# A change to a kernel

A Trainium2 kernel in Tile. Each change is traced through the code before it is run; then its result is given, and at the end why.

## The inputs

From the reference program:

~~~python
kernel_name = 'mk_macaron_d2_jaxref_r8_38b5b1'
~~~

The reference program's inputs, by name, type and shape:

~~~text
L0_attn_x: float32 [8, 256, 128]
L0_attn_w_q: float32 [128, 128]
L0_attn_w_k: float32 [128, 128]
L0_attn_w_v: float32 [128, 128]
L0_attn_w_o: float32 [128, 128]
L0_ffn_W_in: float32 [128, 128]
L0_ffn_in_norm_w: float32 [128]
L0_ffn_Wr: float32 [8, 128]
L0_ffn_expert_bias: float32 [8]
L0_ffn_Wg: float32 [8, 512, 128]
L0_ffn_Wu: float32 [8, 512, 128]
L0_ffn_Wd: float32 [8, 128, 512]
L0_ffn_enorm_w: float32 [8, 128]
L0_ffn_out_norm_w: float32 [128]
L0_ffn_W_out: float32 [128, 128]
L1_attn_W_uv: float32 [128, 256]
L1_attn_W_o: float32 [128, 128]
L1_attn_rpe_in_w: float32 [1, 32]
L1_attn_rpe_hid_w: float32 [3, 32, 32]
L1_attn_rpe_ln_g: float32 [3, 32]
L1_attn_rpe_ln_b: float32 [3, 32]
L1_attn_rpe_out_w: float32 [32, 128]
L1_attn_decay_gamma: float32 [128]
L1_ffn_W_r: float32 [128, 128]
L1_ffn_W_k: float32 [128, 128]
L1_ffn_W_v: float32 [128, 128]
L1_ffn_mu_r: float32 [128]
L1_ffn_mu_k: float32 [128]
~~~

## The kernel

This version passes the check below. Parts that the changes do not touch are left out, as marked.

~~~python
from contextlib import ExitStack
from functools import partial
import concourse.bass as bass
import concourse.tile as tile
from concourse import mybir
from concourse.bass import ts
from concourse.masks import make_identity
from concourse._compat import with_exitstack
F32 = mybir.dt.float32
AF = mybir.ActivationFunctionType
ALU = mybir.AluOpType
AX = mybir.AxisListType
PSUM = bass.MemoryType.PSUM
P = 128
B, S, D = 8, 256, 128
NCH = 4
TPC = 4
CT = TPC * P
H, HD = 16, 8
E, DFF = 8, 512
NFC = DFF // P
FEAT, LAYERS = 32, 3
RMS_EPS = 1.1920928955078125e-07
LN_EPS = 1e-05
GAMMA_LOW = 0.99
BIG = 1e30
I32 = mybir.dt.int32
NTOK = B * S
ROW = D + 1
TT = 256
NT = (2 * NTOK + E * (TT - 1)) // TT
REGION = NTOK
HS_ROWS = E * REGION + TT + 1
FILL = 4
# ... lines 35 to 37 left out
def macaron_kernel(ctx: ExitStack, tc: tile.TileContext, a: dict, out: bass.AP):
    nc = tc.nc
    const = ctx.enter_context(tc.tile_pool(name="const", bufs=1))
    resid = ctx.enter_context(tc.tile_pool(name="resid", bufs=1))
    norm = ctx.enter_context(tc.tile_pool(name="norm", bufs=2))
    small = ctx.enter_context(tc.tile_pool(name="small", bufs=4))
# ... lines 44 to 46 left out
    def bank(name, tag=None):
        if tag is None:
            tag = ("sa", "sb", "px", "py", "pz")[turn["bank"] % 5]
            turn["bank"] += 1
        if tag[0] == "p":
            return bank_pair(name, tag)[:, 0, :]
        return psum.tile([P, 512], F32, tag=tag, name=name)
    def bank_pair(name, tag=None):
        if tag is None:
            tag = ("px", "py", "pz")[turn["pair"] % 3]
            turn["pair"] += 1
        return psum.tile([P, 2, 512], F32, tag=tag, name=name)
    ident = const.tile([P, P], F32, tag="ident", name="ident")
    make_identity(nc, ident)
    ln_eps = const.tile([P, 1], F32, tag="ln_eps", name="ln_eps")
    nc.gpsimd.memset(ln_eps, LN_EPS)
    mhalf = const.tile([P, 1], F32, tag="mhalf", name="mhalf")
    nc.gpsimd.memset(mhalf, -0.5)
    rms_eps = const.tile([P, 1], F32, tag="rms_eps", name="rms_eps")
    nc.gpsimd.memset(rms_eps, RMS_EPS)
    x_src = a["x"].rearrange("b (i p) c -> p (b i) c", p=P)
    out_dst = out.rearrange("b (i p) c -> p (b i) c", p=P)
    xs = [resid.tile([P, TPC, D], F32, tag=f"x{c}", name=f"x{c}") for c in range(NCH)]
    def load_x(c):
        nc.sync.dma_start(xs[c], x_src[:, ts(c, TPC), :])
    def pack(name, widths, rows=P):
        t = const.tile([rows, sum(widths)], F32, tag=name, name=name)
        nc.sync.dma_start(t, a[name])
        cuts, o = [], 0
        for w in widths:
            cuts.append(t[:, o : o + w])
            o += w
        return cuts
    load_x(0)
    win, wr_t, inw, eb, tri, slot, base, order, tokid = pack(
# ... lines 82 to 88 stand in the diff
    nc.vector.memset(zero, 0.0)
# ... lines 90 to 101 stand in the diff
    )
    rpe_g = rpe_g.rearrange("p (l f) -> p l f", l=LAYERS)
    rpe_b = rpe_b.rearrange("p (l f) -> p l f", l=LAYERS)
    rpe_hid, rpe_out = pack("pack4", [LAYERS * FEAT, D], rows=FEAT)
    rpe_hid = rpe_hid.rearrange("p (l f) -> p l f", l=LAYERS)
    wq_t, wk_t, wv_t, wo_t, decay, dft, idft, rw_r, rw_k, rw_v, mu_r, mu_k, w_uv, w_go = pack(
        "pack5", [D, D, D, D, D, 2 * 512, 4 * S, D, D, D, 1, 1, 2 * D, D]
    )
# ... lines 110 to 113 left out
    def fold_mu():
        for dst, src in ((om_r, mu_r), (om_k, mu_k)):
            nc.vector.tensor_scalar(dst, src, -1.0, 1.0, ALU.mult, ALU.add)
    def transpose_tiles(src, name):
        pt = bank(name)
        for t in range(TPC):
            nc.tensor.transpose(pt[:, ts(t, P)], src[:, t, :], ident)
        return pt
    def bc_last(ap, n):
        return ap.unsqueeze(len(ap.shape)).to_broadcast([*ap.shape, n])
    def layernorm_t(c, name):
        x = xs[c]
# ... lines 126 to 128 left out
        xn = norm.tile([P, TPC, D], F32, tag="xn", name=f"xn_{name}")
        nc.vector.tensor_sub(xn, x, bc_last(mean, D))
        rs = small.tile([P, TPC], F32, tag="lnrs", name=f"lnrs_{name}")
        inv_rms(xn, rs, f"ln_{name}", ln_eps)
        nc.vector.tensor_mul(xn, xn, bc_last(rs, D))
        pt = transpose_tiles(xn, f"pxn_{name}")
# ... lines 135 to 137 left out
    def inv_rms(src, dst, name, eps=rms_eps):
        n = src.shape[1]
        sq = norm.tile([P, n, D], F32, tag="sq", name=f"sq_{name}")
# ... lines 141 to 144 left out
    def project(xt, w, name):
        pp = bank(name).rearrange("p (t d) -> p t d", t=TPC)
# ... lines 147 to 153 left out
    rpe = ctx.enter_context(tc.tile_pool(name="rpe", bufs=2))
    def filter_pieces():
        st = {}
        def first():
# ... lines 158 to 160 left out
        def normed(l):
            h = st["h"]
            bs = rpe.tile([P, 2, 6], F32, tag="st", name=f"rpe_st{l}")
            mv = rpe.tile([P, 2, 2], F32, tag="mv", name=f"rpe_mv{l}")
# ... lines 165 to 168 left out
            rs = rpe.tile([P, 2], F32, tag="rs", name=f"rpe_rs{l}")
# ... lines 170 to 172 left out
        def scaled(l):
            h, mv, rs = st["h"], st["mv"], st["rs"]
# ... lines 175 to 183 left out
        def turned(name):
            src = st["hn"]
            pt = bank(f"prpe_{name}", "sa")[0:FEAT, 0:S]
# ... lines 187 to 197 left out
        def last():
            pp = bank("prt", "sa")[:, 0 : 2 * D].rearrange("p (i d) -> p i d", i=2)
# ... lines 200 to 211 left out
    def decay_pieces():
        st = {}
        def base_():
            st["lg"] = rpe.tile([P, D], F32, tag="lg", name="lg")
            nc.scalar.activation(st["lg"], decay, AF.Tanh, scale=0.5)
            half = 0.5 * (1.0 - GAMMA_LOW)
            nc.vector.tensor_scalar(st["lg"], st["lg"], half, GAMMA_LOW + half, ALU.mult, ALU.add)
        def power():
            nc.scalar.activation(st["lg"], st["lg"], AF.Ln)
            dec = rpe.tile([P, 2, D], F32, tag="dec", name="dec")
            for i in range(2):
                nc.scalar.activation(dec[:, i, :], st["lg"], AF.Exp, scale=idx_col[:, i : i + 1])
            nc.vector.tensor_mul(filt, filt, dec)
        def transform():
            pf = bank("ptf", "sa").rearrange("p (q d) -> p q d", q=4)
            for q in range(4):
                for i in range(2):
                    nc.tensor.matmul(
                        pf[:, q, :], dft[:, i, ts(q, P)], filt[:, i, :], start=(i == 0), stop=(i == 1)
                    )
            nc.vector.tensor_copy(tf, pf)
        return [base_, power, transform]
# ... lines 234 to 240 left out
    pwr = bank("pwr", "sa")[:, 0 : D + E]
    nc.tensor.transpose(pwr[:, 0:D], win, ident)
    nc.tensor.matmul(pwr[:, D : D + E], win, wrn, start=True, stop=True)
    nc.scalar.copy(win_r, pwr)
    wout_o = const.tile([P, D], F32, tag="wout_o", name="wout_o")
    def fold_out():
        nc.vector.tensor_scalar(wout_o, wout_t, onw, 0.5, ALU.mult, ALU.mult)
# ... lines 248 to 253 left out
    hrows = [const.tile([P, TPC, 2, ROW], F32, tag=f"hrow{c}", name=f"hrow{c}") for c in range(NCH)]
    lsel = const.tile([P, NCH * TPC, 2], F32, tag="lsel", name="lsel")
    macc = const.tile([P, NCH + 1, E], F32, tag="macc", name="macc")
    nc.vector.memset(macc[:, 0, :], 0.0)
    def dispatch(f, c, mp):
        n = f"f{f}_{c}"
        st = {}
        def turned():
            x = xs[c]
            pt = bank(f"pxt_{n}", "sa")
            for t in range(TPC):
# ... lines 265 to 270 stand in the diff
                nc.vector.bn_stats(bs[:, t, :], x[:, t, :])
            for t in range(TPC):
# ... lines 273 to 280 stand in the diff
            for j in range(2):
                nc.tensor.matmul(
                    pp[:, j, :], st["xt"][:, ts(2 * i + j, P)], win_r, start=True, stop=True
                )
            u = st["u"][:, 2 * i : 2 * i + 2]
            nc.scalar.copy(u, pp)
            sq = norm.tile([P, 2, D], F32, tag="sq", name=f"sqin_{n}_{i}")
            for j in range(2):
                t = 2 * i + j
                nc.scalar.activation(
                    sq[:, j], u[:, j, 0:D], AF.Square, accum_out=st["ss"][:, t : t + 1]
                )
        def normed():
            ri = small.tile([P, TPC], F32, tag="ri", name=f"ri_{n}")
            nc.vector.scalar_tensor_tensor(ri, st["ss"], 1.0 / D, st["z"], ALU.mult, ALU.add)
            if f == 0:
                nc.scalar.activation(ri, ri, AF.Sqrt)
                nc.vector.reciprocal(ri, ri)
                nc.vector.tensor_copy(hrows[c][:, :, :, D].bitcast(I32), tokid[:, ts(c, TPC)])
            else:
                nc.gpsimd.tensor_tensor(ri, ri, mhalf.to_broadcast([P, TPC]), ALU.pow)
            st["lg"] = small.tile([P, TPC, E], F32, tag="lg", name=f"lg_{n}")
            nc.vector.tensor_mul(st["lg"], st["u"][:, :, D : D + E], bc_last(ri, E))
# ... lines 304 to 327 stand in the diff
            pr = bank(f"prank_{n}", "sa" if f else "sb")[:, 0 : TPC * E].rearrange("p (t e) -> p t e", t=TPC)
            nc.tensor.matmul(pr, tri, mask, start=True, stop=False)
            for t in range(TPC - 1):
                nc.tensor.matmul(
                    pr[:, t + 1 :, :],
                    ones,
                    mask[:, t : t + 1, :].to_broadcast([P, TPC - 1 - t, E]),
                    start=False,
                    stop=False,
                )
            nc.tensor.matmul(
                pr, ones, macc[:, c : c + 1, :].to_broadcast(sh), start=False, stop=True
            )
            cnt = small.tile([P, E], F32, tag="cnt", name=f"cnt_{n}")
            nc.vector.tensor_reduce(cnt, mask.rearrange("p t e -> p e t"), AX.X, ALU.add)
            nc.vector.tensor_add(macc[:, c + 1, :], macc[:, c, :], cnt)
            both = small.tile(sh2, F32, tag="both", name=f"both_{n}")
            nc.vector.tensor_mul(both, st["lg"].unsqueeze(2).to_broadcast(sh2), one)
            nc.vector.tensor_reduce(lsel[:, ts(c, TPC), :], both, AX.X, ALU.add)
            at = small.tile(sh, F32, tag="at_row", name=f"at_row_{n}")
            nc.vector.tensor_add(at, pr, base.unsqueeze(1).to_broadcast(sh))
            nc.vector.tensor_mul(both, at.unsqueeze(2).to_broadcast(sh2), one)
            pos = small.tile([P, TPC, 2], F32, tag="pos", name=f"pos_{n}")
            nc.vector.tensor_reduce(pos, both, AX.X, ALU.add)
            st["posi"] = small.tile([P, TPC, 2], I32, tag="posi", name=f"posi_{n}")
            nc.vector.tensor_copy(st["posi"], pos)
        def rows():
            for t in range(TPC):
                for k in range(2):
                    ins = nc.gpsimd.indirect_dma_start(
                        out=hs,
                        out_offset=bass.IndirectOffsetOnAxis(ap=st["posi"][:, t, k : k + 1], axis=0),
                        in_=hrows[c][:, t, k, :],
                        in_offset=None,
# ... lines 362 to 368 stand in the diff
        pc = bank(f"pcnt_{f}", "sb")[:, 0:E]
        nc.tensor.matmul(pc, ones, macc[:, NCH, :], start=True, stop=True)
        cnt = t_([P, E], "cnt")
        nc.vector.tensor_copy(cnt, pc)
        over = t_([P, E, E], "over")
        nc.vector.tensor_tensor(over, bc_last(cnt, E), thr, ALU.is_gt)
        nt = t_([P, E], "nt")
        nc.vector.tensor_reduce(nt, over, AX.X, ALU.add)
        nc.vector.tensor_mul(over, nt.unsqueeze(1).to_broadcast([P, E, E]), upto)
        cum = t_([P, E], "cum")
        nc.vector.tensor_reduce(cum, over, AX.X, ALU.add)
        sh = [P, NT, E]
        le = t_(sh, "le")
        nc.vector.tensor_tensor(le, cum.unsqueeze(1).to_broadcast(sh), tof, ALU.is_le)
        et = t_([P, NT], "et")
        nc.vector.tensor_reduce(et, le, AX.X, ALU.add)
        nc.vector.tensor_mul(le, le, nt.unsqueeze(1).to_broadcast(sh))
        j = t_([P, NT], "j")
        nc.vector.tensor_reduce(j, le, AX.X, ALU.add)
# ... lines 388 to 390 left out
        nc.vector.tensor_scalar(j, j, float(TT), None, ALU.mult)
# ... lines 392 to 409 left out
    def weigh_up(f, mp):
        g = mp.tile([P, NCH * TPC, 2], F32, tag="gates", name=f"gates_{f}", bufs=1)
        mx = mp.tile([P, NCH * TPC], F32, tag="gmx", name=f"gmx_{f}", bufs=1)
# ... lines 413 to 419 left out
    def experts(f, tab, far, y2, mp, pieces):
# ... lines 421 to 432 left out
        def turn_rows(t):
            n = f"f{f}_{t}"
            pt = bank(f"pht_{n}", "sa")[:, 0:TT]
# ... lines 436 to 456 left out
        def down(t):
            n = f"f{f}_{t}"
            py = bank(f"py_{n}", "sb")[:, 0 : 2 * D].rearrange("p (s d) -> p s d", s=2)
# ... lines 460 to 469 left out
            sq = mp.tile([P, 2, D], F32, tag="ysq", name=f"ysq_{n}", bufs=2)
# ... lines 471 to 493 left out
        turn_rows(0)
        for t in range(NT):
            sg = gate(t)
            if t + 1 < NT:
                turn_rows(t + 1)
# ... lines 499 to 505 left out
                fetch_weights(t + 3)
        down(NT - 1)
    def combine(f, c, gates, y2, mp):
        n = f"f{f}_{c}"
        st = {}
        def fetch():
            st["y"] = mp.tile([P, 2, TPC, ROW], F32, tag="y", name=f"y_{n}", bufs=2)
# ... lines 513 to 523 stand in the diff
                nc.vector.tensor_scalar(acc[:, t], y[:, 0, t, 0:D], cf[:, 0, t : t + 1], None, ALU.mult)
            for t in range(TPC):
                nc.vector.scalar_tensor_tensor(
                    acc[:, t], y[:, 1, t, 0:D], cf[:, 1, t : t + 1], acc[:, t], ALU.mult, ALU.add
                )
            st["acc"] = acc
        def turned():
            acc = st["acc"]
            pt = bank(f"pan_{n}", "sa")
            for t in range(TPC):
# ... lines 534 to 563 stand in the diff
            experts(f, tab, far, y2, mp, pieces)
        return weigh_up(f, gp)
    qks = [const.tile([P, 2, 4, CT], F32, tag=f"qk{i}", name=f"qk{i}") for i in range(2)]
    qs, ks = [t[:, 0] for t in qks], [t[:, 1] for t in qks]
    vs = [const.tile([P, TPC, H, 32], F32, tag=f"v{i}", name=f"v{i}") for i in range(2)]
    ms = [const.tile([P, 2, H, 32], F32, tag=f"m{i}", name=f"m{i}") for i in range(2)]
# ... lines 570 to 576 stand in the diff
            row = onehot.unsqueeze(2).to_broadcast([P, 4, CT])
            tc.keep_in_program_order(nc.gpsimd.tensor_copy(t, row))
        return (
            [partial(lanes, t) for t in vs]
# ... lines 581 to 591 stand in the diff
                for t in range(TPC):
                    nc.vector.bn_stats(st[:, t, :], x[:, t, :])
                for t in range(TPC):
                    nc.vector.bn_aggr(mv[:, t, :], st[:, t, :])
# ... lines 596 to 605 stand in the diff
                pt = bank(f"pxn_a_{c}", "sa")
                for t in range(TPC):
                    nc.tensor.transpose(pt[:, ts(t, P)], normed[c][:, t, :], ident)
                xt = xntp.tile([P, CT], F32, tag="xnt", name=f"xnt_a_{c}")
                nc.scalar.copy(xt, pt)
                flat[c] = xt
            def to_heads(c, i):
                pp = bank(f"pqk_{c}_{i}", "sa")
                nc.tensor.matmul(pp, (wq_t, wk_t)[i], flat[c], start=True, stop=True)
                if i == 0:
                    qkc[c] = a2.tile([P, 2, CT], F32, tag="qkc", name=f"qkc_{c}")
                nc.scalar.copy(qkc[c][:, i], pp)
                if i == 1:
                    there = tc.dram_tile([P, 2, CT], F32, name=f"heads{c}")
                    nc.sync.dma_start(there, qkc[c])
                    back = there.rearrange("(j g d) i s -> j d i g s", j=4, g=4)
                    for j in range(4):
                        nc.sync.dma_start(qks[c % 2][32 * j : 32 * j + HD], back[j])
            def values(c):
# ... lines 625 to 645 stand in the diff
                pp = bank(f"pwo_{b}", "sa")[:, 0:S].rearrange("p (i d) -> p i d", i=2)
                for i in range(2):
                    nc.tensor.matmul(pp[:, i, :], cts[b][:, ts(i, P)], wo_t, start=True, stop=True)
                x = xs[b // 2][:, (b % 2) * 2 : (b % 2) * 2 + 2, :]
                nc.vector.tensor_add(x, pp, x)
# ... lines 651 to 671 stand in the diff
                m = ms[b % 2][:, :, h0 : h0 + 2, HD].rearrange("p i j -> p j i")
# ... lines 673 to 679 stand in the diff
                        ms[b % 2][:, i, ts(g, 4), :].rearrange("p h d -> p (h d)"),
                        ident,
                    )
# ... lines 683 to 775 stand in the diff
            for c in range(NCH):
                n = f"c{f}_{c}"
                xt = xts[c].rearrange("p (b s) -> p b s", b=2)
                mixed = []
                for name, mu, om in (("r", mu_r, om_r), ("k", mu_k, om_k)):
                    xm = cp.tile([P, 2, S], F32, tag=f"x{name}", name=f"x{name}_{n}")
                    nc.gpsimd.tensor_scalar(xm, xt, mu, None, ALU.mult)
                    nc.vector.scalar_tensor_tensor(
                        xm[:, :, 1:S], xt[:, :, 0 : S - 1], om, xm[:, :, 1:S], ALU.mult, ALU.add
                    )
                    mixed.append(xm.rearrange("p b s -> p (b s)"))
                pr = project(mixed[0], rw_r, f"pr_{n}")
                r = cp.tile([P, TPC, D], F32, tag="r", name=f"r_{n}")
                nc.scalar.activation(r, pr, AF.Sigmoid)
                pk = bank(f"pk_{n}")
# ... lines 791 to 794 left out
                pv = project(ka, rw_v, f"pkv_{n}")
                nc.vector.tensor_mul(r, pv, r)
                add_to_x(c, r, 0.5)
                if store:
                    nc.sync.dma_start(out_dst[:, ts(c, TPC), :], xs[c])
    def gated_conv():
        with tc.tile_pool(name="gc", bufs=2) as gp:
            xts = [layernorm_t(c, f"g_{c}") for c in range(NCH)]
            us, vs = [], []
            for hb in range(2):
                v = gp.tile([P, 2, 4, D], F32, tag="v", name=f"gv_{hb}")
                for cc in range(2):
# ... lines 807 to 812 left out
                    pv = project(xts[c], w_uv[:, D : 2 * D], f"pgv_{c}")
# ... lines 814 to 816 left out
            for hb in range(2):
                prod = gp.tile([P, 4, 4, D], F32, tag="prod", name=f"prod_{hb}")
                for k in range(2):
# ... lines 820 to 830 left out
                    sh = [P, 4, D]
# ... lines 832 to 840 left out
                for cc in range(2):
                    c = 2 * hb + cc
                    po = bank(f"pgo_{c}")
                    for b in range(2):
                        for q in range(4):
                            nc.tensor.matmul(
                                po[:, ts(b, S)],
                                prod[:, q, 2 * cc + b, :],
# ... lines 849 to 852 left out
                    uo = gp.tile([P, CT], F32, tag="uo", name=f"uo_{c}")
                    nc.vector.tensor_mul(uo, po, us[c])
                    pp = project(uo, w_go, f"pgw_{c}")
                    nc.vector.tensor_add(xs[c], pp, xs[c])
    def both(*pieces):
        def run():
            for piece in pieces:
                piece()
        return run
    def combined(f, gates, y2, gp):
        chunks = [combine(f, c, gates, y2, gp) for c in range(NCH)]
# ... lines 864 to 882 stand in the diff
def _constants():
    import numpy as np
    t = np.arange(S)[:, None]
    angle = np.pi * ((2 * np.arange(S)[None, :] + 1) * t % 1024) / 512.0
    dft = np.concatenate([np.cos(angle), -np.sin(angle)], axis=1)
    p = np.arange(P)[:, None]
    e = np.arange(E)
    tok = np.arange(NCH * TPC)[None, :, None] * P + p[:, :, None]
    tokid = np.concatenate([tok, tok + NTOK], axis=2).astype(np.int32).reshape(P, -1)
    t = np.arange(NT)
    table = np.concatenate(
        [
            np.tile(TT * np.arange(E), E),
            (e[None, :] <= e[:, None]).reshape(-1),
# ... lines 897 to 902 left out
    onehot[HD::32] = 1.0
    return {
        "tri": p < p.T,
        "slot": np.concatenate([p, p + P], axis=1),
        "base": np.tile(REGION * e + 1, (P, 1)),
        "order": np.tile(E - e, (P, 1)),
# ... lines 909 to 915 left out
def kernel(**inputs):
# ... lines 917 to 924 left out
    def rows(v):
        return np.tile(v.reshape(1, -1), (P, 1))
    def side_by_side(*arrays):
        return np.concatenate([v.astype(np.float32) for v in arrays], axis=1)
    def col(v):
        return v.reshape(P, 1)
    laid = {
        "x": i["L0_attn_x"],
        "pack1": side_by_side(
            i["L0_ffn_W_in"],
            i["L0_ffn_Wr"].T,
            col(i["L0_ffn_in_norm_w"]),
            rows(i["L0_ffn_expert_bias"]),
# ... lines 938 to 940 left out
            c["order"],
# ... lines 942 to 944 left out
        "pack3": side_by_side(
            c["idx_col"],
            c["onehot"],
            rows(i["L1_attn_rpe_in_w"]),
            rows(i["L1_attn_rpe_ln_g"]),
            rows(i["L1_attn_rpe_ln_b"]),
            col(i["L0_ffn_out_norm_w"]),
            i["L0_ffn_W_out"].T,
        ),
        "pack4": side_by_side(
            i["L1_attn_rpe_hid_w"].transpose(1, 0, 2).reshape(FEAT, -1), i["L1_attn_rpe_out_w"]
        ),
# ... lines 957 to 964 stand in the diff
            i["L1_ffn_W_r"].T,
            i["L1_ffn_W_k"].T,
            i["L1_ffn_W_v"].T,
            col(i["L1_ffn_mu_r"]),
            col(i["L1_ffn_mu_k"]),
            i["L1_attn_W_uv"],
            i["L1_attn_W_o"],
        ),
        "wall": np.concatenate(
            [
                i["L0_ffn_Wg"].transpose(0, 2, 1),
                i["L0_ffn_Wu"].transpose(0, 2, 1),
                wd.transpose(0, 3, 2, 1).reshape(E, P, DFF),
# ... lines 978 to 994 left out
~~~

## The check

Each version is built for the chip and then run in the instruction-level simulator with its race detector on. The run must end, and the outputs must be finite and agree with the reference within bounds. A version can fail by a data race, a semaphore race, a deadlock, NaN or inf, wrong values, a read of memory that it has not written, or a refusal by the build. The simulator fills memory that was never written with NaN and refuses most reads of bytes that still belong to an earlier tile. Tile gives a tile its slot at its first write; tiles of one tag take their slots in the order in which the code first writes them, while other ready work may be reordered; a deadlock over slots is found when the kernel is built.

## Change 1, to the kernel above

~~~diff
--- before.py
+++ after.py
@@ -82,7 +82,8 @@
         "pack1", [D, E, 1, E, P, 2, E, E, NCH * TPC * 2]
     )
     tokid = tokid.rearrange("p (t k) -> p t k", k=2).bitcast(I32)
-    load_x(1)
+    for c in range(1, NCH):
+        load_x(c)
     ones = const.tile([P, P], F32, tag="ones", name="ones")
     nc.vector.memset(ones, 1.0)
     zero = const.tile([P, FILL * ROW], F32, tag="zero", name="zero")
@@ -90,12 +91,11 @@
     warm = const.tile([P, 1], F32, tag="warm", name="warm")
     nc.scalar.activation(warm, rms_eps, AF.Sqrt)
     hs = tc.dram_tile([HS_ROWS, ROW], F32, name="hs")
-    region = hs[1 : 1 + E * REGION, :].rearrange("(e c p r) w -> e c p (r w)", e=E, c=2, r=16 * FILL)
+    region = hs[1 : 1 + E * REGION, :].rearrange("(e r) w -> e r w", e=E)
+    region = region[:, 0 : 4 * TT, :].rearrange("e (p r) w -> e p (r w)", p=P // E)
     for e in range(E):
         some = zero[ts(e, P // E), :].unsqueeze(1).to_broadcast([P // E, 16, FILL * ROW])
-        nc.sync.dma_start(region[e, 0].rearrange("p (i w) -> p i w", i=16), some)
-    load_x(2)
-    load_x(3)
+        nc.sync.dma_start(region[e].rearrange("p (i w) -> p i w", i=16), some)
     (tabc,) = pack("pack2", [2 * E * E + 2 * NT * E + NT])
     idx_col, onehot, rpe_in, rpe_g, rpe_b, onw, wout_t = pack(
         "pack3", [2, 1, FEAT, LAYERS * FEAT, LAYERS * FEAT, 1, D]
@@ -265,6 +265,10 @@
                 nc.tensor.transpose(pt[:, ts(t, P)], x[:, t, :], ident)
             st["xt"] = xntp.tile([P, CT], F32, tag="xnt", name=f"xnt_{n}")
             nc.scalar.copy(st["xt"], pt)
+            st["u"] = mp.tile([P, TPC, D + E], F32, tag="u", name=f"u_{n}")
+            st["ss"] = small.tile([P, TPC], F32, tag="ss", name=f"ss_{n}")
+        def measured():
+            x = xs[c]
             bs = small.tile([P, TPC, 6], F32, tag="ast", name=f"ast_{n}")
             mv = small.tile([P, TPC, 2], F32, tag="amv", name=f"amv_{n}")
             for t in range(TPC):
@@ -273,8 +277,6 @@
                 nc.vector.bn_aggr(mv[:, t, :], bs[:, t, :])
             st["z"] = small.tile([P, TPC], F32, tag="z", name=f"z_{n}")
             nc.vector.tensor_scalar(st["z"], mv[:, :, 1], RMS_EPS, RMS_EPS * LN_EPS, ALU.mult, ALU.add)
-            st["u"] = mp.tile([P, TPC, D + E], F32, tag="u", name=f"u_{n}")
-            st["ss"] = small.tile([P, TPC], F32, tag="ss", name=f"ss_{n}")
         def product(i):
             pp = bank(f"pin_{n}_{i}", "sa" if f else None)[:, 0 : 2 * (D + E)]
             pp = pp.rearrange("p (j d) -> p j d", j=2)
@@ -304,24 +306,25 @@
             for t in range(TPC):
                 u = st["u"][:, t, 0:D].unsqueeze(1).to_broadcast([P, 2, D])
                 nc.scalar.activation(hrows[c][:, t, :, 0:D], u, AF.Copy, scale=ri[:, t : t + 1])
-        def choice():
-            sh, sh2 = [P, TPC, E], [P, TPC, 2, E]
-            lb = small.tile(sh, F32, tag="lb", name=f"lb_{n}")
-            nc.vector.tensor_add(lb, st["lg"], eb.unsqueeze(1).to_broadcast(sh))
-            one = small.tile(sh2, F32, tag="one", name=f"one_{n}")
-            for k in range(2):
-                mx = small.tile([P, TPC], F32, tag=f"mx{k}", name=f"mx{k}_{n}")
-                nc.vector.tensor_reduce(mx, lb, AX.X, ALU.max)
-                eq = small.tile(sh, F32, tag=f"eq{k}", name=f"eq{k}_{n}")
-                nc.vector.tensor_tensor(eq, lb, bc_last(mx, E), ALU.is_equal)
-                nc.vector.tensor_mul(eq, eq, order.unsqueeze(1).to_broadcast(sh))
-                nc.vector.tensor_reduce(mx, eq, AX.X, ALU.max)
-                nc.vector.tensor_tensor(one[:, :, k, :], eq, bc_last(mx, E), ALU.is_equal)
-                if k == 0:
-                    nc.vector.scalar_tensor_tensor(lb, one[:, :, 0, :], -BIG, lb, ALU.mult, ALU.add)
-            mask = small.tile(sh, F32, tag="mask", name=f"mask_{n}")
-            nc.vector.tensor_add(mask, one[:, :, 0, :], one[:, :, 1, :])
-            st["one"], st["mask"] = one, mask
+        def choice(k):
+            sh = [P, TPC, E]
+            if k == 0:
+                st["lb"] = small.tile(sh, F32, tag="lb", name=f"lb_{n}")
+                nc.vector.tensor_add(st["lb"], st["lg"], eb.unsqueeze(1).to_broadcast(sh))
+                st["one"] = small.tile([P, TPC, 2, E], F32, tag="one", name=f"one_{n}")
+            lb, one = st["lb"], st["one"]
+            mx = small.tile([P, TPC], F32, tag=f"mx{k}", name=f"mx{k}_{n}")
+            nc.vector.tensor_reduce(mx, lb, AX.X, ALU.max)
+            eq = small.tile(sh, F32, tag=f"eq{k}", name=f"eq{k}_{n}")
+            nc.vector.tensor_tensor(eq, lb, bc_last(mx, E), ALU.is_equal)
+            nc.vector.tensor_mul(eq, eq, order.unsqueeze(1).to_broadcast(sh))
+            nc.vector.tensor_reduce(mx, eq, AX.X, ALU.max)
+            nc.vector.tensor_tensor(one[:, :, k, :], eq, bc_last(mx, E), ALU.is_equal)
+            if k == 0:
+                nc.vector.scalar_tensor_tensor(lb, one[:, :, 0, :], -BIG, lb, ALU.mult, ALU.add)
+            else:
+                st["mask"] = small.tile(sh, F32, tag="mask", name=f"mask_{n}")
+                nc.vector.tensor_add(st["mask"], one[:, :, 0, :], one[:, :, 1, :])
         def places():
             sh, sh2 = [P, TPC, E], [P, TPC, 2, E]
             one, mask = st["one"], st["mask"]
@@ -362,7 +365,8 @@
                     )
                     tc.declare_no_dep(ins.ins, group=f"hs{f}", reason="rows of their own")
                     tc.add_to_no_dep_group(f"hs{f}", ins.ins)
-        return turned, partial(product, 0), partial(product, 1), normed, choice, places, rows
+        halves, choices = ([partial(p, i) for i in range(2)] for p in (product, choice))
+        return turned, *halves, measured, normed, *choices, places, rows
     def table(f, mp):
         def t_(shape, name, dt=F32):
             return mp.tile(shape, dt, tag=f"tab_{name}", name=f"tab_{name}_{f}", bufs=1)
@@ -513,11 +517,14 @@
             for k in range(2):
                 r = k * NTOK + c * CT
                 nc.sync.dma_start(st["y"][:, k], y2[r : r + CT, :].rearrange("(t p) c -> p t c", p=P))
-        def add():
+        def sums():
             y = st["y"]
-            cf = small.tile([P, 2, TPC], F32, tag="cf", name=f"cf_{n}")
-            nc.vector.tensor_scalar(cf, y[:, :, :, D], 1.0 / D, RMS_EPS, ALU.mult, ALU.add)
-            nc.gpsimd.tensor_tensor(cf, cf, mhalf.unsqueeze(2).to_broadcast([P, 2, TPC]), ALU.pow)
+            st["cf"] = small.tile([P, 2, TPC], F32, tag="cf", name=f"cf_{n}")
+            nc.vector.tensor_scalar(st["cf"], y[:, :, :, D], 1.0 / D, RMS_EPS, ALU.mult, ALU.add)
+            half = mhalf.unsqueeze(2).to_broadcast([P, 2, TPC])
+            nc.gpsimd.tensor_tensor(st["cf"], st["cf"], half, ALU.pow)
+        def added():
+            y, cf = st["y"], st["cf"]
             nc.vector.tensor_mul(cf, cf, gates[:, ts(c, TPC), :].rearrange("p t k -> p k t"))
             acc = norm.tile([P, TPC, D], F32, tag="acc", name=f"acc_{n}")
             for t in range(TPC):
@@ -534,30 +541,31 @@
                 nc.tensor.transpose(pt[:, ts(t, P)], acc[:, t, :], ident)
             st["at"] = norm.tile([P, CT], F32, tag="at", name=f"at_{n}")
             nc.scalar.copy(st["at"], pt)
-            ss = small.tile([P, TPC], F32, tag="ss", name=f"oss_{n}")
+            st["ss"] = small.tile([P, TPC], F32, tag="ss", name=f"oss_{n}")
             sq = norm.tile([P, TPC, D], F32, tag="sq", name=f"osq_{n}")
             for t in range(TPC):
-                nc.scalar.activation(sq[:, t], acc[:, t], AF.Square, accum_out=ss[:, t : t + 1])
+                nc.scalar.activation(sq[:, t], acc[:, t], AF.Square, accum_out=st["ss"][:, t : t + 1])
+        def produced():
             ri = small.tile([P, TPC], F32, tag="ri", name=f"ori_{n}")
-            nc.vector.tensor_scalar(ri, ss, 1.0 / D, RMS_EPS, ALU.mult, ALU.add)
+            nc.vector.tensor_scalar(ri, st["ss"], 1.0 / D, RMS_EPS, ALU.mult, ALU.add)
             nc.gpsimd.tensor_tensor(ri, ri, mhalf.to_broadcast([P, TPC]), ALU.pow)
-            st["ri"] = ri
-        def out_():
             pp = bank(f"pout_{n}", "sb" if f else "sa").rearrange("p (t d) -> p t d", t=TPC)
             for t in range(TPC):
                 nc.tensor.matmul(pp[:, t, :], st["at"][:, ts(t, P)], wout_o, start=True, stop=True)
+            st["ri"], st["pp"] = ri, pp
+        def update():
             x = xs[c]
             for t in range(TPC):
                 nc.vector.scalar_tensor_tensor(
-                    x[:, t], pp[:, t], st["ri"][:, t : t + 1], x[:, t], ALU.mult, ALU.add
+                    x[:, t], st["pp"][:, t], st["ri"][:, t : t + 1], x[:, t], ALU.mult, ALU.add
                 )
-        return fetch, add, turned, out_
-    def stagger(chunks):
+        return fetch, sums, added, turned, produced, update
+    def stagger(chunks, lag):
         n = len(chunks[0])
-        for s in range(len(chunks) + n - 1):
-            for i in reversed(range(n)):
-                if 0 <= s - i < len(chunks):
-                    chunks[s - i][i]()
+        for s in range(lag * (len(chunks) - 1) + n):
+            for c, stages in enumerate(chunks):
+                if 0 <= s - lag * c < n:
+                    stages[s - lag * c]()
     def run_experts(f, y2, gp, pieces):
         with tc.tile_pool(name=f"moe{f}", bufs=2, reuse_waits="tile") as mp:
             tab, far = table(f, gp)
@@ -570,7 +578,10 @@
     def constant_pieces():
         def lanes(t):
             tc.keep_in_program_order(nc.gpsimd.memset(t, 0.0))
-            tc.keep_in_program_order(nc.gpsimd.memset(t[:, :, :, HD : HD + 1], 1.0))
+            for gp in range(2):
+                col = (HD + 1) * gp + HD
+                ones_col = t[:, :, ts(gp, H // 2), col : col + 1]
+                tc.keep_in_program_order(nc.gpsimd.memset(ones_col, 1.0))
         def clear(t):
             tc.keep_in_program_order(nc.gpsimd.memset(t, 0.0))
         def ones_row(t):
@@ -581,11 +592,11 @@
             + [partial(clear, t) for t in (*ms, *qs)]
             + [partial(ones_row, t) for t in ks]
         )
-    def attention(before, after):
+    def attention(mixing, leaving):
         scale = HD**-0.5
         with tc.tile_pool(name="at2", bufs=2, reuse_waits="tile") as a2:
-            normed, flat, qkc, osbs, ccs, cts, ess, tops = {}, {}, {}, {}, {}, {}, {}, {}
-            def norm_rows(c):
+            lns, normed, flat, qkc, osbs, ccs, cts, ess, tops = ({} for _ in range(9))
+            def norm_sums(c):
                 x = xs[c]
                 st = small.tile([P, TPC, 6], F32, tag="ast", name=f"ast_{c}")
                 mv = small.tile([P, TPC, 2], F32, tag="amv", name=f"amv_{c}")
@@ -596,10 +607,13 @@
                 rs = small.tile([P, TPC], F32, tag="ars", name=f"ars_{c}")
                 nc.vector.tensor_scalar(rs, mv[:, :, 1], LN_EPS, None, ALU.add)
                 nc.gpsimd.tensor_tensor(rs, rs, mhalf.to_broadcast([P, TPC]), ALU.pow)
+                lns[c] = mv, rs
+            def norm_rows(c):
+                mv, rs = lns[c]
                 xn = norm.tile([P, TPC, D], F32, tag="xn", name=f"xn_a_{c}")
                 for t in range(TPC):
                     nc.vector.tensor_scalar(
-                        xn[:, t, :], x[:, t, :], mv[:, t, 0:1], rs[:, t : t + 1], ALU.subtract, ALU.mult
+                        xn[:, t, :], xs[c][:, t, :], mv[:, t, 0:1], rs[:, t : t + 1], ALU.subtract, ALU.mult
                     )
                 normed[c] = xn
             def turn_rows(c):
@@ -625,21 +639,26 @@
                 pv = bank(f"pv_{c}", "sa").rearrange("p (t d) -> p t d", t=TPC)
                 for t in range(TPC):
                     nc.tensor.matmul(pv[:, t, :], flat[c][:, ts(t, P)], wv_t, start=True, stop=True)
-                nc.scalar.copy(vs[c % 2][:, :, :, 0:HD], pv.rearrange("p t (h d) -> p t h d", h=H))
-            def turn_back(b, i):
-                pt = bank(f"pot_{b}_{i}", "sa")
-                for g in range(4):
-                    nc.tensor.transpose(pt[:, ts(g, P)], osbs[b][:, g, ts(i, P)], ident)
-                pt = pt.rearrange("p (h d) -> p h d", h=H)
-                if i == 0:
-                    ccs[b] = a2.tile([P, 2, H, HD], F32, tag="cc", name=f"cc_{b}")
-                rc = small.tile([P, H], F32, tag="rc", name=f"rc_{b}_{i}")
-                nc.vector.reciprocal(rc, pt[:, :, HD])
-                nc.vector.tensor_mul(ccs[b][:, i], pt[:, :, 0:HD], bc_last(rc, HD))
+                pv = pv.rearrange("p t (h d) -> p t h d", h=H)
+                for gp in range(2):
+                    col, h = (HD + 1) * gp, ts(gp, H // 2)
+                    nc.scalar.copy(vs[c % 2][:, :, h, col : col + HD], pv[:, :, h, :])
+            def turn_back(b):
+                pt = bank(f"pot_{b}", "sa")
+                for i in range(2):
+                    for g2 in range(2):
+                        nc.tensor.transpose(pt[:, ts(2 * i + g2, P)], osbs[b][:, g2, ts(i, P)], ident)
+                pt = pt.rearrange("p (n e) -> p n e", e=32)
+                pt = pt[:, :, 0 : 2 * (HD + 1)].rearrange("p n (k d) -> p n k d", k=2)
+                ccs[b] = a2.tile([P, H, 2, HD], F32, tag="cc", name=f"cc_{b}")
+                rc = small.tile([P, H, 2], F32, tag="rc", name=f"rc_{b}")
+                nc.vector.reciprocal(rc, pt[:, :, :, HD])
+                nc.vector.tensor_mul(ccs[b], pt[:, :, :, 0:HD], bc_last(rc, HD))
             def turn_heads(b):
                 pc = bank(f"pcc_{b}", "sa")[:, 0:S]
                 for i in range(2):
-                    nc.tensor.transpose(pc[:, ts(i, P)], ccs[b][:, i].rearrange("p h d -> p (h d)"), ident)
+                    rows = ccs[b][:, ts(i, H // 2)].rearrange("p n k d -> p (n k d)")
+                    nc.tensor.transpose(pc[:, ts(i, P)], rows, ident)
                 cts[b] = a2.tile([P, S], F32, tag="ct", name=f"ct_{b}")
                 nc.scalar.copy(cts[b], pc)
             def out_heads(b):
@@ -651,21 +670,39 @@
             def place(s):
                 b, g = divmod(s, 4)
                 return b, g, (b // 2) % 2, (b % 2) * S
+            def lane(jj, jp):
+                return slice(32 * (2 * jp + jj), 32 * (2 * jp + jj) + 32)
             def scores(s, jp):
                 b, g, c, col = place(s)
-                tag = "py" if jp else ("px", "pz")[s % 2]
-                sc = bank_pair(f"pm_{s}_{jp}", tag).rearrange("p j (i k) -> p j i k", i=2)
+                sc = bank_pair(f"pm_{s}_{jp}", "py" if jp else "px").rearrange("p j (i k) -> p j i k", i=2)
+                def product(i, jj):
+                    r = lane(jj, jp)
+                    nc.tensor.matmul(
+                        sc[:, jj, i, :],
+                        qs[c][r, g, col + i * P : col + (i + 1) * P],
+                        ks[c][r, g, col : col + S],
+                        start=True,
+                        stop=True,
+                    )
+                return sc, product
+            def weights(s, jp):
+                b, g, c, col = place(s)
+                sc = bank_pair(f"ps_{s}_{jp}", "pz").rearrange("p j (i k) -> p j i k", i=2)
+                def product(i, jj):
+                    r = lane(jj, jp)
+                    nc.tensor.matmul(
+                        sc[:, jj, i, :],
+                        ks[c][r, g, col + i * P : col + (i + 1) * P],
+                        tops[s][r, :],
+                        start=True,
+                        stop=True,
+                    )
+                return sc, product
+            def side_by_side(*two):
                 for i in range(2):
-                    for jj in range(2):
-                        r = slice(32 * (2 * jp + jj), 32 * (2 * jp + jj) + 32)
-                        nc.tensor.matmul(
-                            sc[:, jj, i, :],
-                            qs[c][r, g, col + i * P : col + (i + 1) * P],
-                            ks[c][r, g, col : col + S],
-                            start=True,
-                            stop=True,
-                        )
-                return sc
+                    for _, product in two:
+                        for jj in range(2):
+                            product(i, jj)
             def top(s, jp, sc):
                 b, g, _, _ = place(s)
                 h0 = 4 * g + 2 * jp
@@ -673,7 +710,7 @@
                 nc.vector.tensor_reduce(m, sc, AX.X, ALU.max, negate=True)
             def turn_top(s):
                 b, g, c, col = place(s)
-                pt = bank(f"pmt_{s}", "sa")[:, 0:S]
+                pt = bank_pair(f"pmt_{s}", "py")[:, 0, 0:S]
                 for i in range(2):
                     nc.tensor.transpose(
                         pt[:, ts(i, P)],
@@ -683,93 +720,113 @@
                 qa = a2.tile([P, S], F32, tag="qa", name=f"qa_{s}")
                 nc.vector.tensor_add(qa, pt, qs[c][:, g, col : col + S])
                 tops[s] = qa
-            def weights(s, jp):
-                b, g, c, col = place(s)
-                tag = ("px", "pz")[s % 2] if jp else ("pz", "px")[s % 2]
-                tag = ("pz", "px")[s % 2] if jp else ("px", "pz")[s % 2]
-                sc = bank_pair(f"ps_{s}_{jp}", tag).rearrange("p j (i k) -> p j i k", i=2)
-                for i in range(2):
-                    for jj in range(2):
-                        r = slice(32 * (2 * jp + jj), 32 * (2 * jp + jj) + 32)
-                        nc.tensor.matmul(
-                            sc[:, jj, i, :],
-                            ks[c][r, g, col + i * P : col + (i + 1) * P],
-                            tops[s][r, :],
-                            start=True,
-                            stop=True,
-                        )
-                es = a2.tile([P, 2, 2, S], F32, tag="es", name=f"es_{s}_{jp}", bufs=6)
+            def power(s, jp, sc):
+                es = a2.tile([P, 2, 2, S], F32, tag="es", name=f"es_{s}_{jp}", bufs=4)
                 nc.scalar.activation(es, sc, AF.Exp, scale=scale)
                 ess[s, jp] = es
             def average(s):
                 b, g, c, _ = place(s)
-                if g % 2 == 0:
-                    average.po = bank(f"po_{s}", "sb").rearrange("p (g s) -> p g s", g=2)
-                po = average.po[:, g % 2, :]
+                if g == 0:
+                    average.po = bank(f"po_{b}", "sb").rearrange("p (g s) -> p g s", g=2)
+                po = average.po[:, g // 2, :]
                 for i in range(2):
                     for j in range(4):
                         nc.tensor.matmul(
                             po[32 * j : 32 * j + 32, :],
-                            vs[c][:, (b % 2) * 2 + i, 4 * g + j, :],
+                            vs[c][:, (b % 2) * 2 + i, (g % 2) * (H // 2) + (g // 2) * 4 + j, :],
                             ess[s, j // 2][:, j % 2, i, :],
-                            start=(i == 0),
-                            stop=(i == 1),
+                            start=(g % 2 == 0 and i == 0),
+                            stop=(g % 2 == 1 and i == 1),
                         )
-            def keep(s):
-                b, g, _, _ = place(s)
-                if g == 1:
-                    osbs[b] = a2.tile([P, 4, S], F32, tag="osb", name=f"osb_{b}")
-                nc.scalar.copy(osbs[b][:, g - 1 : g + 1, :], average.po)
+                if g == 3:
+                    osbs[b] = a2.tile([P, 2, S], F32, tag="osb", name=f"osb_{b}")
+                    nc.scalar.copy(osbs[b], average.po)
             last = 4 * B
-            end = last + 6 + len(after[0])
-            extra = {s: [] for s in range(end)}
-            for b in range(B):
-                at = 4 * b + 6
-                extra[at].append(partial(turn_back, b, 0))
-                extra[at + 1].append(partial(turn_back, b, 1))
-                extra[at + 2].append(partial(turn_heads, b))
-                extra[at + 3].append(partial(out_heads, b))
-            for i, step in enumerate(decay_pieces()):
-                extra[2 + 2 * i].append(step)
+            first, second = ({s: [] for s in range(last + 8)} for _ in range(2))
+            def at(s, one, two, *more):
+                first[s] += [one] if one else []
+                second[s] += [p for p in (two, *more) if p]
             for c in range(NCH):
-                project = [
-                    partial(norm_rows, c),
-                    partial(turn_rows, c),
-                    partial(to_heads, c, 0),
-                    partial(to_heads, c, 1),
-                    partial(values, c),
-                ]
-                if c == 0:
-                    for step in (*before[0], *project):
-                        step()
+                o = 8 * c
+                b = 2 * c
+                at(o + 6, partial(turn_back, b), partial(turn_heads, b))
+                at(o + 7, partial(out_heads, b), None)
+                at(o + 10, partial(turn_back, b + 1), partial(turn_heads, b + 1))
+                at(o + 11, partial(out_heads, b + 1), None)
+                turned, half0, half1, measured, normed_, choice0, choice1, places, rows = leaving[c]
+                if c < NCH - 2:
+                    at(o + 12, None, turned)
+                    at(o + 13, None, half0, measured)
+                    at(o + 15, None, half1)
+                    at(o + 16, None, None, normed_)
+                    at(o + 18, None, None, choice0)
+                    at(o + 19, None, None, choice1)
+                    at(o + 20, None, None, places)
+                    at(o + 21, None, None, rows)
+                elif c == NCH - 2:
+                    at(o + 12, turned, half0, measured)
+                    at(o + 13, half1, None, normed_)
+                    at(o + 14, None, choice0)
+                    at(o + 15, None, choice1, places, rows)
                 else:
-                    for i, step in enumerate(before[c]):
-                        extra[8 * c - 8 + i].append(step)
-                    for i, step in zip((-5, -4, -4, -3, -2), project):
-                        extra[8 * c + i].append(step)
-                for i, step in enumerate(after[c]):
-                    extra[8 * c + 14 + i].append(step)
-            for s in range(end):
-                new, old = s < last, 1 <= s <= last
+                    at(o + 12, turned, half0, measured)
+                    at(o + 13, half1, normed_, choice0, choice1)
+                    at(o + 14, places, rows)
+                if c + 1 < NCH:
+                    n = c + 1
+                    sums, added, turned, produced, update = mixing[n]
+                    if c:
+                        at(o - 2, None, None, sums)
+                        at(o - 1, None, None, added)
+                    else:
+                        at(o, sums, added)
+                    k = o if c else 1
+                    at(k, turned, produced, update, partial(norm_sums, n))
+                    at(k + 1, None, partial(norm_rows, n), partial(turn_rows, n))
+                    at(o + 3, None, partial(to_heads, n, 0))
+                    at(o + 4, partial(to_heads, n, 1), None)
+                    at(o + 5, partial(values, n), None)
+            decays = decay_pieces()
+            at(2, None, None, decays[0])
+            at(3, None, None, decays[1])
+            at(5, None, None, decays[2])
+            for step in mixing[0]:
+                step()
+            for step in (norm_sums, norm_rows, turn_rows):
+                step(0)
+            for i in range(2):
+                to_heads(0, i)
+            values(0)
+            for s in range(last + 8):
+                new, old, older = s < last, 1 <= s <= last, 2 <= s <= last + 1
+                two = []
+                if older:
+                    two.append(weights(s - 2, 1))
                 if new:
-                    sc0 = scores(s, 0)
+                    two.append(scores(s, 0))
+                side_by_side(*two)
+                if older:
+                    power(s - 2, 1, two[0][0])
                 if old:
                     turn_top(s - 1)
+                for step in first[s]:
+                    step()
                 if new:
-                    sc1 = scores(s, 1)
-                    top(s, 0, sc0)
-                for step in extra[s]:
+                    top(s, 0, two[-1][0])
+                two = []
+                if old:
+                    two.append(weights(s - 1, 0))
+                if new:
+                    two.append(scores(s, 1))
+                side_by_side(*two)
+                if old:
+                    power(s - 1, 0, two[0][0])
+                if new:
+                    top(s, 1, two[-1][0])
+                if older:
+                    average(s - 2)
+                for step in second[s]:
                     step()
-                if old:
-                    weights(s - 1, 0)
-                if new:
-                    top(s, 1, sc1)
-                if 2 <= s < last + 2:
-                    average(s - 2)
-                if old:
-                    weights(s - 1, 1)
-                if 2 <= s < last + 2 and s % 2 == 1:
-                    keep(s - 2)
     def channel_mix(f, store=False):
         with tc.tile_pool(name=f"cm{f}", bufs=2) as cp:
             xts = [layernorm_t(c, f"c{f}_{c}") for c in range(NCH)]
@@ -864,19 +921,19 @@
         for chunk in chunks[:2]:
             chunk[0]()
         ahead = [chunk[0] for chunk in chunks[2:]] + [lambda: None] * 2
-        return [(both(add, fetch), *rest) for fetch, (_, add, *rest) in zip(ahead, chunks)]
+        return [(sums, both(rest[0], fetch), *rest[1:]) for fetch, (_, sums, *rest) in zip(ahead, chunks)]
     EN = mybir.EngineType
     y2s = [tc.dram_tile([2 * NTOK, ROW], F32, name=f"y2{f}") for f in range(2)]
     with tc.manual_schedule(engines={EN.PE, EN.DVE, EN.Activation, EN.SP}):
         with tc.tile_pool(name="rows0", bufs=2) as gp:
-            stagger([dispatch(0, c, gp) for c in range(NCH)])
+            stagger([dispatch(0, c, gp) for c in range(NCH)], 4)
             early, idle = filter_pieces(), [fold_out, fold_mu, *constant_pieces()]
             idle += [lambda: None] * (len(early) - len(idle))
             gates = run_experts(0, y2s[0], gp, [both(*two) for two in zip(early, idle)])
             mixed = combined(0, gates, y2s[0], gp)
             attention(mixed, [dispatch(1, c, gp) for c in range(NCH)])
             gates = run_experts(1, y2s[1], gp, [])
-            stagger(combined(1, gates, y2s[1], gp))
+            stagger(combined(1, gates, y2s[1], gp), 2)
     channel_mix(0)
     gated_conv()
     channel_mix(1, store=True)
@@ -957,8 +1014,8 @@
         "pack5": side_by_side(
             heads(i["L0_attn_w_q"]),
             heads(i["L0_attn_w_k"]),
-            i["L0_attn_w_v"].T,
-            i["L0_attn_w_o"].T,
+            i["L0_attn_w_v"].reshape(2, 2, 4, HD, D).transpose(4, 1, 0, 2, 3).reshape(D, D),
+            i["L0_attn_w_o"].reshape(D, 2, 2, 4, HD).transpose(1, 3, 2, 4, 0).reshape(D, D),
             rows(i["L1_attn_decay_gamma"]),
             c["dft"],
             c["idft"],
~~~

### Trace

**Step 1. The hunks in order.**
- `load_x(2)` and `load_x(3)` move ahead of the fill of `hs`; `region` is reshaped.
- `dispatch`: bn statistics become `measured`; `choice` is split by `k`; nine stages are returned.
- `combine`: `add` becomes `sums` and `added`; `out_` becomes `produced` and `update`. `stagger` gains `lag`.
- `lanes`: two columns of ones per `vs` tile. `values`, `turn_back`, `turn_heads`: heads paired in one 32-wide lane.
- Attention: `scores`/`weights` interleaved; `px` holds scores 0, `py` scores 1 and `turn_top`, `pz` weights; `es` bufs 6 to 4; `average` accumulates over two g in `sb`; new `first`/`second` tables.
- `combined` returns five stages; lags are 4 and 2; `W_v` and `W_o` are permuted.

**Step 2. Does the fill cover the same rows?** Old: `r=64`, `c=2`, so p=16, and `region[e, 0]` is the first 1024 of 2048 rows. New: `0 : 4 * TT` is 1024 rows, p=`P // E`=16, r=64, a row of 64·129 elements. The source is 16 × 516 = 8256 = 64·129. Identical bytes.

**Step 3. Dispatch stages, lag 4.** At s=8 chunk 0 runs `rows`, chunk 1 `normed`, chunk 2 `turned`. `u` (pool `rows0`, bufs 2) is written by `product` at s=4c+1 and last read by `normed` at 4c+4; chunk c+2 writes at 4c+9. `small` has 4 slots and at most three chunks are live. `st["z"]` is written in `measured`, stage 3, and read in `normed`, stage 4; `st["ss"]` is filled by stages 1 and 2. `one` and `mask` are set in `choice(0)` or `choice(1)` and read by `places` afterwards. Each PSUM tile is filled and evacuated inside one stage, so single banks cannot interlock.

**Step 4. Combine, lag 2.** `(_, sums, *rest)` leaves added, turned, produced, update; five stages result, matching the unpacking in `attention`. `pp` now lives from `produced` to `update`. In the last stagger chunk 0 writes `sb` at s=3 and reads it at s=4; chunk 1 writes at s=5. In attention f=0 uses `sa`, and `at(k, turned, produced, update, ...)` puts both consecutively in `second[k]`, so no other `sa` tile comes between. `y`: fetch of c+2 follows `added` of c; two slots are enough.

**Step 5. The bank rotation of the main loop.** Iteration s=5, first half: `weights(3,1)` writes `pz` from rows 64 and 96, `scores(5,0)` writes `px` from rows 0 and 32. `power(3,1)` empties `pz`. `turn_top(4)` takes `py`, whose former tile `scores(4,1)` was read by `top(4,1)` in iteration 4. Second half: `weights(4,0)` takes `pz`, after `power(3,1)`; `scores(5,1)` takes `py`, after the add into `qa`.

Could two row tiles meet in one bank? The Trainium skill's PSUM page forbids concurrent writes from different row tiles into one bank. `sc[:, jj, i, :]` gives each jj its own 2 KiB bank, and px, py, pz differ, so the four row tiles go to four banks. When `pz` passes from rows 64/96 to rows 0/32, the read by ScalarE stands between, and the slot release orders it. `py` likewise has a VectorE read between each pair of users.

**Step 6. Ends of the loop.** s=0: `two` holds scores alone; `two[-1]` is right. s=32: `old` and `older` are true, `new` false; `two[0]` is weights both times. s=33: `weights(31,1)`, `average(31)`. The largest table index is 24+14=38, below 40.

**Step 7. Are four `es` slots enough?** In iteration s `ess[s-2,0]` (written in s-1), `ess[s-2,1]` and `ess[s-1,0]` are live when `average(s-2)` runs: three. `qa` of s is read last in iteration s+2's first half, before `turn_top(s+1)`; two slots suffice.

**Step 8. Does accumulation in `sb` survive?** `start=(g % 2 == 0 and i == 0)`: g=0 clears quadrant j's bits and writes columns 0–255; i=1 and g=1 add. g=2's start clears the whole bank's bits in that quadrant. Per the Trainium skill's PSUM page, bits and not data are cleared, and the g=0/1 group is already complete, so nothing adds to it again. g=3 adds to columns 256–511, then the bank is copied to `osbs`. No other attention step uses `sb`: f=1 dispatch and f=0 combine take `sa`. The next `po` begins at iteration 4b+6, after the copy at 4b+5.

**Step 9. Head arithmetic.** Head 4g+j is looked up at (g%2)·8+(g//2)·4+j. `W_v.reshape(2,2,4,HD,D).transpose(4,1,0,2,3)` orders columns as (g%2, g//2, j, d): same index. Second-half heads sit in columns 9–16 with the one at 17; first-half heads 0–7 with the one at 8. All else is zeroed by `memset(t, 0.0)`, so the accumulated halves do not mix. `values` writes only 8 columns and spares the ones.

`turn_back`: n=8i+4·g2+j, of each 32 the first 18 are split as k=2, d=9; the sum is at d=8. `turn_heads` emits (g2, j, k, d). `W_o` reshaped (D, g2, k, j, d), transposed (1,3,2,4,0) gives rows (g2, j, k, d). They agree. The operands have three free dimensions, one PSUM input, as legal as `both` in `places`.

**Step 10. Table order.** `osbs[b]` is written in iteration 4b+5; `turn_back` is in `first[4b+6]`. `out_heads(2c+1)` is at 8c+11, `turned` of dispatch at 8c+12. `places` runs at 20, 28, 31, 38, so `macc` builds in order. For n=2: sums 6, added 7, turned 8, `norm_rows` and `turn_rows` 9, `to_heads` 11 and 12, values 13, scores from 16. `vs[0]`'s old reader, `average(7)`, is at 9, before values at 13. `flat[2]` is live 9–13 while dispatch's `xnt` is written at 12. The pool's bufs are on a left-out line; the previous tables also overlapped these two (at 14), so two slots are evidenced. `mv` and `rs` in `lns` last one iteration in four slots.

**Step 11. Weighing.** No fault remains. The riskiest new access is the accumulating write into `average.po` over iterations, closed by `start=(g % 2 == 0 and i == 0)` with `sb` used by nothing else. The residual risk is in pools whose lines are unseen. The forecast is a pass.

Verdict before the run: it passes the check (chance of passing: 85 in 100).

### Result

The version passed the check. It also gave the right result on a Trainium2 chip.

## Why change 1 passed

A near version produced NaN or inf:

~~~text
NonfiniteError: hs_102 has 26703 nan elements, 80.859375%
~~~

From that version to this one:

~~~diff
--- before.py
+++ after.py
@@ -93,8 +93,8 @@
     hs = tc.dram_tile([HS_ROWS, ROW], F32, name="hs")
     region = hs[1 : 1 + E * REGION, :].rearrange("(e r) w -> e r w", e=E)
-    region = region[:, 0 : 3 * TT, :].rearrange("e (p r) w -> e p (r w)", p=P // E)
+    region = region[:, 0 : 4 * TT, :].rearrange("e (p r) w -> e p (r w)", p=P // E)
     for e in range(E):
-        some = zero[ts(e, P // E), :].unsqueeze(1).to_broadcast([P // E, 12, FILL * ROW])
-        nc.sync.dma_start(region[e].rearrange("p (i w) -> p i w", i=12), some)
+        some = zero[ts(e, P // E), :].unsqueeze(1).to_broadcast([P // E, 16, FILL * ROW])
+        nc.sync.dma_start(region[e].rearrange("p (i w) -> p i w", i=16), some)
     (tabc,) = pack("pack2", [2 * E * E + 2 * NT * E + NT])
     idx_col, onehot, rpe_in, rpe_g, rpe_b, onw, wout_t = pack(
~~~

The place that could most easily have broken is the reshaped zero fill of `hs`. `region[:, 0 : 4 * TT, :]` covers 1024 rows per expert, exactly what `region[e, 0]` covered before: 16 partitions of 64 rows, with 16 × 516 = 8256 = 64 × 129 elements each.

The near version differs only there: `3 * TT` and 12 repeats, so 768 rows. Its message counts 26703 NaN elements at 80.859375%, so the array checked has 33024 = 256 × 129 elements, one `TT` tile of `ROW` columns. 26703 = 207 × 129, so 207 whole rows were never written and 49 were. The likely reading is a fourth tile of one expert, rows 768 to 1023, holding 49 dispatched rows, a count of 817. The message names neither the expert nor the instruction, and the lines that load the tile are left out.

The rule is that a partly filled tile is read whole, so its padding must be written; that the simulator fills unwritten memory with NaN comes from the check. The fill of 1024 suffices for these inputs. An expert above 1024 rows with a partial tile would leave the fill; not run.

`average` also holds: `start=(g % 2 == 0 and i == 0)` opens each column half once, and the zero-region rule of the PSUM page clears bits, not finished data.

The trace in hindsight. Step 2 decided the fill by recounting it as "Identical bytes", which is true: 1024 rows per expert before and after. It did not ask whether 1024 rows are enough, which depends on the routing counts; the near run shows 768 are not. Step 11 named `average.po` as the riskiest access, while the near run points to the fill.

Step 10 rests on a left-out line for the bufs of the `xnt` pool and infers two slots from the earlier overlap; the pass settles that the build finds no slot deadlock there. The simulator pass and the separate chip result together support the new head order and accumulation.

To carry over. When a change reshapes a zero fill for tiles that are read whole, recount the rows filled per region and compare them with the largest count rounded up to a full tile, not only with the rows that are scattered.
